# A change to a kernel

A Trainium2 kernel in raw Bass. Each change is traced through the code before it is run; then its result is given, and at the end why.

## The inputs

The reference program's inputs, by name, type and shape:

~~~text
L0_attn_x: float32 [2, 1024, 128]
L0_attn_W_qkv_v: float32 [32, 128]
L0_attn_W_qkv_u: float32 [384, 32]
L0_attn_W_o_v: float32 [32, 128]
L0_attn_W_o_u: float32 [128, 32]
L0_ffn_gate_w: float32 [128, 32]
L0_ffn_shared_gate_w: float32 [128, 256]
L0_ffn_shared_up_w: float32 [128, 256]
L0_ffn_shared_down_w: float32 [256, 128]
L0_ffn_routed_gate_w: float32 [32, 128, 256]
L0_ffn_routed_up_w: float32 [32, 128, 256]
L0_ffn_routed_down_w: float32 [32, 256, 128]
~~~

## The kernel

This version passes the check below. Parts that the changes do not touch are left out, as marked.

~~~python
from contextlib import ExitStack
import concourse.bass as bass
from concourse import mybir
F32 = mybir.dt.float32
BF16 = mybir.dt.bfloat16
I32 = mybir.dt.int32
U32 = mybir.dt.uint32
ALU = mybir.AluOpType
ACT = mybir.ActivationFunctionType
AX_X = mybir.AxisListType.X
P = 128
BANK = 512
TILES = 16
QUADS = TILES // 4
TOKENS = TILES * P
EXPERTS = 32
INNER = 256
WROW = 3 * INNER
SLOT_TILES = (TOKENS + EXPERTS * (P - 1)) // P
LAST_TILES = SLOT_TILES // 8 * 8
ROW = P + 4
NOWHERE = 4 * TOKENS
EPS = 1e-5
RSQRT_SEED = 0x5F3759DF
NEWTON_STEPS = 3
HEADS = 16
HD = 8
SEQ = 1024
GH = 4
GROUPS = 2 * HEADS // GH
UNITS = 2 * GROUPS
CHUNKS = SEQ // P
QW = 512
STEPS = CHUNKS * GH
AHEAD = 6
MBLOCKS = GH * QW // P
Q_OF_K = (3, 2, 1)
MROW = 96
SCALE = float(HD) ** -0.5
class Tally:
    def __init__(self, sem):
        self.sem, self.base, self.n = sem, 0, 0
    def done(self, ins):
        ins.then_inc(self.sem, 1)
        self.n += 1
        return self.base + self.n
ORDER = [(1, m) for m in range(AHEAD, MBLOCKS)] + [(2, m) for m in range(AHEAD)]
MAXIMA = [ORDER[2 * c:2 * c + 2] for c in range(CHUNKS)]
def ring_signals(n, j, r):
    tiles_per_ffn = len(range(r % 4, SLOT_TILES, 4))
    return 16 * n * tiles_per_ffn + 4 * (j - r % 4)
def at_least(eng, sem, value):
    if not isinstance(value, int) or value > 0:
        eng.wait_ge(sem, value)
def build(nc, x_in, w_qkv_v, w_qkv_ut, w_o_v, w_o_ut, gate_w, sh_gate, sh_up, sh_down, r_gate, r_up, r_down, out):
    x_view = x_in.rearrange("b (t p) h -> p (b t) h", p=P)
    out_view = out.rearrange("b (t p) h -> p (b t) h", p=P)
    with ExitStack() as ctx:
        def sb(name, shape, dt=F32):
            return ctx.enter_context(nc.sbuf_tensor(name, shape, dt))
        def sem(name):
            return ctx.enter_context(nc.semaphore(name))
        rows_dram = [nc.dram_tensor(f"rows{n}", (SLOT_TILES * P, ROW), F32, kind="Internal").ap() for n in range(2)]
        y_dram = [nc.dram_tensor(f"y{n}", (TOKENS, P), F32, kind="Internal").ap() for n in range(2)]
        q_dram = nc.dram_tensor("q_parts", (3, 2 * P // GH, GH * SEQ), BF16, kind="Internal").ap()
        k_dram = nc.dram_tensor("k_parts", (3, 2 * P, SEQ), BF16, kind="Internal").ap()
        pair = [ctx.enter_context(nc.psum_tensor(f"pair{i}", [P, 2 * BANK], F32)) for i in range(2)]
        bank = [pair[i // 2][:, i % 2 * BANK:(i % 2 + 1) * BANK] for i in range(4)]
        bank += [ctx.enter_context(nc.psum_tensor(f"bank{i}", [P, BANK], F32))[:, :] for i in range(4, 8)]
        w_exp = sb("w_exp", [P, EXPERTS * WROW])
# ... lines 71 to 84 left out
        before = sb("before", [P, P], BF16)
        onesb = sb("onesb", [P, P], BF16)
        iota_i = sb("iota_i", [P, EXPERTS], I32)
        rev = sb("rev", [P, EXPERTS])
        slot_tile_i = sb("slot_tile_i", [P, 1], I32)
        slot_tile = sb("slot_tile", [P, 1])
        zeros = sb("zeros", [P, EXPERTS])
        empty_row = sb("empty_row", [P, ROW])
# ... lines 93 to 98 left out
        shift = sb("shift", [P, TILES])
        top = sb("top", [P, TILES])
        rtop = sb("rtop", [P, TILES])
        escore = sb("escore", [P, TILES])
        score = sb("score", [P, TILES])
        count_i = sb("count_i", [P, EXPERTS], I32)
        slots_of = sb("slots_of", [P, EXPERTS])
        slots_to = sb("slots_to", [P, EXPERTS])
        base_e = sb("base_e", [P, EXPERTS])
        below = sb("below", [P, EXPERTS])
        eid = sb("eid", [P, 1])
        slot_f = sb("slot_f", [P, TILES])
        slot_i = sb("slot_i", [P, TILES], I32)
        woff = sb("woff", [1, P], I32)
        xe = [sb(f"xe{i}", [P, ROW]) for i in range(4)]
        xeT = [sb(f"xeT{i}", [P, P]) for i in range(2)]
# ... lines 115 to 120 left out
        hT_sb = [arena[:, 7 * BANK + i * INNER:7 * BANK + (i + 1) * INNER] for i in range(2)]
# ... lines 122 to 128 left out
        place = flat2[:, 1024:1536].rearrange("p (t e) -> p t e", e=EXPERTS)
# ... lines 130 to 147 left out
        prefilled = [sem(f"prefilled{n}") for n in range(2)]
# ... lines 149 to 166 left out
        slots_ready = sem("slots_ready")
# ... lines 168 to 173 left out
        xe_loaded = [sem(f"xe_loaded{i}") for i in range(4)]
        xeT_ps = sem("xeT_ps")
# ... lines 176 to 182 left out
        y_done = sem("y_done")
        ids_done = sem("ids_done")
# ... lines 185 to 225 left out
        def _(sp):
            for g in range(QUADS):
                sp.dma_start(xres[:, quad(g), :], x_view[:, quad(g), :]).then_inc(x_loaded[g], 16)
            for dst, src in ((gate_sb[:, :], gate_w), (w_sh[:, 0:INNER], sh_gate), (w_sh[:, INNER:2 * INNER], sh_up),
                             (w_sh[:, 2 * INNER:].rearrange("p (c h) -> p c h", c=2), sh_down.rearrange("(c p) h -> p c h", p=P)),
                             (wv_sb[:, :], w_qkv_v), (wut_sb[:, :], w_qkv_ut), (wov_sb[:, :], w_o_v), (wout_sb[:, :], w_o_ut)):
                sp.dma_start(dst, src).then_inc(small_loaded, 16)
            sp.wait_ge(consts_ready, 1)
            def prefill(n):
                sp.dma_start(rows_dram[n].rearrange("(j p) r -> p j r", p=P),
                             empty_row[:, :].unsqueeze(1).broadcast_to([P, SLOT_TILES, ROW])).then_inc(prefilled[n], 16)
            prefill(0)
            w3 = w_exp[:, :].rearrange("p (e w) -> p e w", w=WROW)
            step = EXPERTS // 4
            for e in range(0, EXPERTS, step):
                sp.dma_start(w3[:, e:e + step, 0:INNER], r_gate[e:e + step].rearrange("e h i -> h e i")).then_inc(experts_loaded, 16)
                sp.dma_start(w3[:, e:e + step, INNER:2 * INNER], r_up[e:e + step].rearrange("e h i -> h e i")).then_inc(experts_loaded, 16)
                for c in range(2):
                    sp.dma_start(w3[:, e:e + step, 2 * INNER + c * P:2 * INNER + (c + 1) * P],
                                 r_down[e:e + step, c * P:(c + 1) * P, :].rearrange("e p h -> p e h")).then_inc(experts_loaded, 16)
            def ffn(n):
                sp.wait_ge(scattered, 16 * TILES * (n + 1))
                def load(j, r):
                    at_least(sp, xeT_ps, n * SLOT_TILES + j - 3)
                    at_least(sp, ids_done, n * SLOT_TILES + j - 3)
                    sp.dma_start(xe[r][:, :], rows_dram[n][bass.ds(j * P, P), :]).then_inc(xe_loaded[r], 16)
                for r in range(4):
                    load(r, r)
                with sp.Fori(1, SLOT_TILES // 4) as k:
                    for r in range(4):
                        load(4 * k + r, r)
                for j in range(SLOT_TILES // 4 * 4, SLOT_TILES):
                    load(j, j % 4)
                for i in range(4):
                    sp.wait_ge(y_stored[i], ring_signals(n + 1, i, i))
                y_view = y_dram[n].rearrange("(t p) h -> p t h", p=P)
                for g in range(QUADS):
                    sp.dma_start(y_back[:, quad(g), :], y_view[:, quad(g), :]).then_inc(y_loaded[g], 16)
            def attention():
                def store_parts(i):
                    b, half = i // 4, i % 2
                    sp.wait_ge(part2_sb, i + 1)
                    if i // 2 % 2:
                        sp.dma_start(k_dram[:, b * P:(b + 1) * P, half * QW:(half + 1) * QW].rearrange("c p t -> p c t"),
                                     part_sb[i % 4]).then_inc(parts_stored[i % 4], 16)
                    else:
                        for c in range(3):
                            dst = q_dram[c, b * P // GH:(b + 1) * P // GH, half * GH * QW:(half + 1) * GH * QW]
                            sp.dma_start(dst.rearrange("r (h t) -> r h t", t=QW), part_sb[i % 4][:, c, :])\
                                .then_inc(parts_stored[i % 4], 16)
                def load_stacks(g, r):
                    row = 0
                    for part, n in enumerate(Q_OF_K):
                        rows = slice(row, row + n * HD)
                        row += n * HD
                        q = q_dram[0:n, bass.ds(g * HD, HD), :]
                        k = k_dram[part, bass.ds(g * GH * HD, GH * HD), :].rearrange("(d h) t -> d (h t)", h=GH)
                        sp.dma_start(q_stack[r][rows, :, :, :].rearrange("p a h t -> p (a h t)"), q).then_inc(stack_loaded[r], 16)
                        sp.dma_start(k_stack[r][rows, :, :].rearrange("p h t -> p (h t)"),
                                     k.unsqueeze(0).broadcast_to([n, HD, GH * SEQ])).then_inc(stack_loaded[r], 16)
                def load_m(u):
                    half, r = u[1] % 2, u[1] // 2 % 2
                    sp.wait_ge(mT_ready, u[0] + 1)
                    for c in range(3):
                        dst = q_stack[r][MROW + c:MROW + c + 1, half, :, :].rearrange("o h t -> o (h t)")
                        src = mT[c * MBLOCKS:(c + 1) * MBLOCKS, :]
                        sp.dma_start(dst, src).then_inc(m_loaded[half], 16)
                for i in range(4):
                    store_parts(i)
                sp.wait_ge(stacks_cleared, 1)
                for i in range(4):
                    sp.wait_ge(parts_stored[i], 16 * part_stores(i))
                load_stacks(0, 0)
                load_stacks(1, 1)
                for i in range(4, 8):
                    store_parts(i)
                for i in range(4):
                    sp.wait_ge(parts_stored[i], 32 * part_stores(i))
                load_m((0, 0))
                with sp.Fori(0, GROUPS // 2 - 1) as k:
                    for s in range(4):
                        load_m((4 * k + s + 1, s + 1))
                        if s % 2:
                            sp.wait_ge(pv_done, CHUNKS * (4 * k + s + 1))
                            load_stacks(2 * k + s // 2 + 2, s // 2)
                for s in range(3):
                    load_m((UNITS - 4 + s + 1, s + 1))
# ... lines 313 to 316 left out
            for g in range(QUADS):
                sp.wait_ge(out_ready, g + 1)
                sp.dma_start(out_view[:, quad(g), :], xres[:, quad(g), :]).then_inc(stored, 16)
            sp.wait_ge(stored, 16 * QUADS)
        @block.gpsimd
        def _(pool):
            own = Tally(pool_own)
            nc.gpsimd.memset(empty_row[:, 0:P], 0.0)
            nc.gpsimd.memset(empty_row[:, P:ROW].bitcast(I32), NOWHERE).then_inc(consts_ready, 1)
            nc.gpsimd.memset(identf[:, :], 0.0)
            nc.gpsimd.memset(identb[:, :], 0.0)
            nc.gpsimd.memset(before[:, :], 1.0)
            nc.gpsimd.memset(onesb[:, :], 1.0)
            nc.gpsimd.memset(zeros[:, :], 0.0)
            nc.gpsimd.iota(xn[:, :, P:ROW].bitcast(I32), pattern=[[P, TILES], [0, 4]], base=0, channel_multiplier=1)
            nc.gpsimd.iota(slot_tile_i[:, :], pattern=[[0, 1]], base=0, channel_multiplier=1)
            w = own.done(nc.gpsimd.iota(iota_i[:, :], pattern=[[-1, EXPERTS]], base=EXPERTS, channel_multiplier=0))
            pool.wait_ge(pool_own, w)
            nc.gpsimd.affine_select(out=identf[:, :], in_=identf[:, :], compare_op=ALU.not_equal, fill=1.0,
                                    base=0, pattern=[[-1, P]], channel_multiplier=1)
            nc.gpsimd.affine_select(out=identb[:, :], in_=identb[:, :], compare_op=ALU.not_equal, fill=1.0,
                                    base=0, pattern=[[-1, P]], channel_multiplier=1)
            nc.gpsimd.affine_select(out=before[:, :], in_=before[:, :], compare_op=ALU.is_gt, fill=0.0,
                                    base=0, pattern=[[1, P]], channel_multiplier=-1)
            nc.gpsimd.tensor_copy(slot_tile[:, :], slot_tile_i[:, :])
            nc.gpsimd.tensor_copy(rev[:, :], iota_i[:, :]).then_inc(consts_ready, 1)
            for i in range(2):
                nc.gpsimd.memset(q_stack[i][:, :, :, :].bitcast(F32), 0.0)
                nc.gpsimd.memset(k_stack[i][0:MROW, :, :].bitcast(F32), 0.0)
            pool.wait_ge(pool_own, own.done(nc.gpsimd.memset(v_all[:, :, :], 1.0)))
            for i in range(2):
                w = own.done(nc.gpsimd.memset(k_stack[i][MROW:P, :, :], 1.0))
            pool.wait_ge(pool_own, w)
            pool.sem_inc(stacks_cleared, 1)
            def ffn(n):
                pool.wait_ge(prefilled[n], 16)
                for t in range(TILES):
                    if t % 4 == 0:
                        pool.wait_ge(slots_ready, n * QUADS + t // 4 + 1)
                    nc.gpsimd.indirect_dma_start(
                        rows_dram[n], bass.IndirectOffsetOnAxis(slot_i[:, t:t + 1].bitcast(U32), 0),
                        xn[:, t, :], None).then_inc(scattered, 16)
                def store(j, r):
                    pool.wait_ge(y_done, n * SLOT_TILES + j + 1)
                    pool.sem_inc(stores_begun, 1)
                    nc.gpsimd.indirect_dma_start(
                        y_dram[n], bass.IndirectOffsetOnAxis(slot_token[:, r:r + 1].bitcast(U32), 0),
                        yb[r % 4][:, :], None, bounds_check=TOKENS - 1, oob_is_err=False).then_inc(y_stored[r % 4], 16)
                with pool.Fori(0, SLOT_TILES // 8) as k:
                    for r in range(8):
                        store(8 * k + r, r)
                for j in range(LAST_TILES, SLOT_TILES):
                    store(j, j % 8)
            def attention():
                pool.wait_ge(xn_ready, QUADS + 1)
                nc.gpsimd.memset(mpart[:, :, :], 0.0)
                for i in range(2):
                    last = nc.gpsimd.memset(arena2[:, i], 0.0)
                pool.wait_ge(pool_own, own.done(last))
                def values(g, r):
                    src = v_all[:, bass.ds(g, 1), :].rearrange("p o (c h d) -> p (o c) h d", c=CHUNKS, h=GH)
                    nc.gpsimd.tensor_copy(v_grp[r][:, :, :, 0:HD + 1], src).then_inc(vgrp_ready, 1)
                def m_parts(u, half):
                    pool.wait_ge(smax_read, MBLOCKS * (u + 1))
                    at_least(pool, mT_ps, u)
                    m = rowmax[half][:, :]
                    zero = zeros[:, 0:MBLOCKS]
                    pool.wait_ge(pool_own, own.done(nc.gpsimd.tensor_tensor(mpart[:, 0, :], zero, m, ALU.subtract)))
                    pool.wait_ge(pool_own, own.done(nc.gpsimd.tensor_tensor(mrest[:, :], m, mpart[:, 0, :], ALU.add)))
                    pool.wait_ge(pool_own, own.done(nc.gpsimd.tensor_tensor(mpart[:, 1, :], zero, mrest[:, :], ALU.subtract)))
                    pool.wait_ge(pool_own, own.done(nc.gpsimd.tensor_tensor(mrest[:, :], mrest[:, :], mpart[:, 1, :], ALU.add)))
                    nc.gpsimd.tensor_tensor(mpart[:, 2, :], zero, mrest[:, :], ALU.subtract).then_inc(mparts_ready, 1)
                def rest(i):
                    pool.wait_ge(part0_sb, i + 1)
                    nc.gpsimd.tensor_tensor(rest_sb[i % 2], rest_sb[i % 2], part_sb[i % 4][:, 0, :],
                                            ALU.subtract).then_inc(rest_pool_ready, 1)
                def part2(i):
                    pool.wait_ge(part1_sb, i + 1)
                    nc.gpsimd.tensor_tensor(part_sb[i % 4][:, 2, :], rest_sb[i % 2], part_sb[i % 4][:, 1, :],
                                            ALU.subtract).then_inc(part2_sb, 1)
                for i in range(4):
                    part2(i)
                pool.wait_ge(v_sb, 2)
                values(0, 0)
                values(1, 1)
                for i in (4, 6):
                    rest(i)
                    rest(i + 1)
                    part2(i)
                    part2(i + 1)
                m_parts(0, 0)
                pool.wait_ge(v_act_sb, 2)
                per = 16
                start = own.n
                with pool.Fori(0, GROUPS // 2 - 1) as k:
                    own.base, own.n = start + k * per, 0
                    for s in range(4):
                        m_parts(4 * k + s + 1, (s + 1) % 2)
                        if s % 2:
                            pool.wait_ge(pv_done, 8 * (4 * k + s + 1))
                            values(2 * k + s // 2 + 2, s // 2)
                    assert own.n == per
                own.base, own.n = 0, start + per * (GROUPS // 2 - 1)
                for s in range(3):
                    m_parts(UNITS - 4 + s + 1, (s + 1) % 2)
# ... lines 422 to 425 left out
        def _(act):
            def xnT_out(use, g, b):
                act.wait_ge(xnT_ps, use * QUADS + g + 1)
                nc.scalar.activation(xnT[:, g * BANK:(g + 1) * BANK], b, ACT.Copy).then_inc(xnT_ready, 1)
            def transposed(use, first=0, last=QUADS):
                act.wait_ge(rstd_ready, (1, 2 + first // 2, 4)[use])
                for g in range(first, last + 1):
                    if g < last:
# ... lines 434 to 438 left out
            def ffn(n):
                transposed(2 * n, first=n * (QUADS - 1))
                act.wait_ge(top_ready, n + 1)
                nc.scalar.activation(escore[:, :], top[:, :], ACT.Exp, scale=-1.0).then_inc(escore_ready, 1)
                for i in range(2 * QUADS):
                    act.wait_ge(shg_ps, 8 * n + i + 1)
                    at_least(act, shh_sb, 8 * n + i - 1)
                    nc.scalar.activation(silu_sb[i % 2], bank[5 * (i % 2)][:, :], ACT.Silu).then_inc(shsilu_sb, 1)
                base = n * SLOT_TILES
                def x_out(j, r):
                    act.wait_ge(xeT_ps, base + j + 1)
                    at_least(act, gu_ps, base + j - 1)
                    nc.scalar.activation(xeT[r % 2][:, :], bank[5 + r % 2][:, 0:P], ACT.Copy).then_inc(xeT_sb, 1)
                def silu(j, r):
                    act.wait_ge(gu_ps, base + j + 1)
                    at_least(act, h_done, base + j - 1)
                    nc.scalar.activation(silu_sb[r % 2][:, 0:INNER], bank[r % 2][:, 0:INNER], ACT.Silu).then_inc(silu_done, 1)
                def y_out(j, r):
                    act.wait_ge(y_ps, base + j + 1)
                    at_least(act, y_stored[r % 4], ring_signals(n, j, r))
                    nc.scalar.activation(yb[r % 4][:, :], bank[(4, 7)[r % 2]][:, 0:P], ACT.Copy).then_inc(y_done, 1)
                act.wait_ge(shh_sb, 8 * (n + 1))
                x_out(0, 0)
                def turn(j, r):
                    if not isinstance(j, int) or j + 1 < SLOT_TILES:
                        x_out(j + 1, r + 1)
                    silu(j, r)
                    if not isinstance(j, int) or j >= 3:
                        y_out(j - 3, r + 5)
                for j in range(8):
                    turn(j, j)
                with act.Fori(1, SLOT_TILES // 8) as k:
                    for r in range(8):
                        turn(8 * k + r, r)
                for j in range(LAST_TILES, SLOT_TILES):
                    turn(j, j)
                for j in range(SLOT_TILES - 3, SLOT_TILES):
                    y_out(j, j)
            def attention():
                act.wait_ge(weights_ps, 1)
                for part in range(2):
                    nc.scalar.activation(w_qkv[:, part * P:(part + 1) * P].rearrange("p (g d h) -> p g h d", g=HEADS // GH, h=GH),
                                         bank[7][:, part * P:(part + 1) * P].rearrange("p (g h d) -> p g h d", h=GH, d=HD), ACT.Copy)
# ... lines 482 to 520 left out
                def yT_out(g):
                    act.wait_ge(yT_ps, g + 1)
                    nc.scalar.activation(xnT[:, g * BANK:(g + 1) * BANK], bank[3], ACT.Copy).then_inc(yT_ready, 1)
# ... lines 524 to 540 left out
                def sums_out(u):
                    act.wait_ge(pv_done, CHUNKS * (u + 1))
                    at_least(act, o_ps, u)
                    nc.scalar.activation(oT[:, :], bank[6], ACT.Copy).then_inc(oT_ready, 1)
# ... lines 545 to 562 left out
        def _(dve):
            own = Tally(dve_own)
            def after(ins):
                dve.wait_ge(dve_own, own.done(ins))
            def add_projection(g):
                rows = xres[:, quad(g), :]
                dve.wait_ge(proj_ps, g + 1)
                return nc.vector.tensor_tensor(rows, rows, bank[7].rearrange("p (t h) -> p t h", h=P), ALU.add)\
                    .then_inc(proj_added, 1)
# ... lines 572 to 588 left out
            def rows(g, n):
                for t in range(4 * g, 4 * g + n):
                    ins = nc.vector.tensor_scalar(xn_tile(t), xres[:, t, :], mv[:, t, 0:1], rstd[:, t:t + 1],
                                                  ALU.subtract, ALU.mult)
                ins.then_inc(xn_ready, 1)
            def normalize(use, first=0, last=QUADS):
                if use == 2:
                    first = QUADS - 1
                    add_projection(first)
                    dve.wait_ge(proj_added, QUADS)
                    statistics(first, QUADS)
                elif use:
                    for g in range(first, last):
                        x = xres[:, quad(g), :]
                        dve.wait_ge(y_loaded[g], 16 * ((use + 1) // 2))
                        ins = nc.vector.scalar_tensor_tensor(out=x, in0=y_back[:, quad(g), :], scalar=0.5, in1=x,
                                                             op0=ALU.mult, op1=ALU.add)
                        if use == 3:
                            ins.then_inc(out_ready, 1)
                    if use == 3:
                        return
                    after(ins)
                    statistics(first, last)
                else:
                    for g in range(QUADS):
                        dve.wait_ge(x_loaded[g], 16)
                        statistics(g, g + 1)
                inverse_std(first, last)
                tiles = slice(4 * first, 4 * last)
                nc.vector.scalar_tensor_tensor(out=shift[:, tiles], in0=mv[:, tiles, 0], scalar=-1.0, in1=rstd[:, tiles],
                                               op0=ALU.mult, op1=ALU.mult).then_inc(rstd_ready, 1)
                for g in range(first, last):
                    rows(g, 3)
            def ffn(n):
# ... lines 623 to 633 left out
                after(nc.vector.tensor_reduce(rtop[:, :], cand, AX_X, ALU.max))
                nc.vector.tensor_tensor(onehot3, rev3, wide(rtop[:, :]), ALU.is_equal).then_inc(onehot_ready, 1)
                def sh_product(i):
                    dve.wait_ge(shsilu_sb, 8 * n + i + 1)
                    at_least(dve, shy_ps, 4 * n + i // 2 - 1)
                    nc.vector.tensor_tensor(h_sh[i // 2 % 2][i % 2], bank[1 + 5 * (i % 2)][:, :], silu_sb[i % 2],
                                            ALU.mult).then_inc(shh_sb, 1)
                def sh_add(q):
                    dve.wait_ge(shy_ps, 4 * n + q + 1)
                    nc.vector.scalar_tensor_tensor(out=xres[:, quad(q), :], in0=bank[7].rearrange("p (t h) -> p t h", h=P),
                                                   scalar=0.5, in1=xres[:, quad(q), :], op0=ALU.mult, op1=ALU.add)\
                        .then_inc(shy_added, 1)
                dve.wait_ge(escore_ready, n + 1)
                after(nc.vector.tensor_scalar(escore[:, :], escore[:, :], 1.0, None, ALU.add))
                after(nc.vector.reciprocal(score[:, :], escore[:, :]))
                sh_product(0)
                after(nc.vector.tensor_tensor(xn[:, :, 0:P], xn[:, :, 0:P], score[:, :].unsqueeze(2).broadcast_to([P, TILES, P]), ALU.mult))
                dve.wait_ge(ranks_ready, n + 1)
                count = bank[4][:, 0:EXPERTS]
                after(nc.vector.tensor_scalar(count_i[:, :], count, float(P - 1), None, ALU.add))
                after(nc.vector.tensor_scalar(count_i[:, :], count_i[:, :], 7, 7, ALU.logical_shift_right, ALU.logical_shift_left))
                after(nc.vector.tensor_copy(slots_of[:, :], count_i[:, :]))
                after(nc.vector.tensor_tensor_scan(slots_to[:, :], slots_of[:, :], zeros[:, :], 0.0, ALU.add, ALU.add))
                after(nc.vector.tensor_tensor(base_e[:, :], slots_to[:, :], slots_of[:, :], ALU.subtract))
                ranks = bank[3].rearrange("p (t e) -> p t e", e=EXPERTS)
                for g in range(QUADS):
                    q = quad(g)
                    after(nc.vector.tensor_tensor(place[:, q], ranks[:, q], base_e[:, :].unsqueeze(1).broadcast_to([P, 4, EXPERTS]),
                                                  ALU.add))
                    after(nc.vector.tensor_tensor(place[:, q], place[:, q], onehot3[:, q], ALU.mult))
                    after(nc.vector.tensor_reduce(slot_f[:, q], place[:, q], AX_X, ALU.add))
                    nc.vector.tensor_copy(slot_i[:, q], slot_f[:, q]).then_inc(slots_ready, 1)
                    if g < 3:
                        sh_product(g + 1)
                after(nc.vector.tensor_scalar(below[:, :], slots_to[:, :], 1.0 / P, None, ALU.mult))
                after(nc.vector.tensor_scalar(below[:, :], below[:, :], slot_tile[:, 0:1], None, ALU.is_le))
                after(nc.vector.tensor_reduce(eid[:, :], below[:, :], AX_X, ALU.add))
                nc.vector.tensor_scalar(eid[:, :], eid[:, :], float(EXPERTS - 1), float(WROW), ALU.min, ALU.mult).then_inc(eid_ready, 1)
                sh_add(0)
                sh_product(4)
                dve.wait_ge(eid_row, n + 1)
                nc.vector.tensor_copy(woff[:, :], bank[4][0:1, P:2 * P]).then_inc(woff_ready, 1)
                sh_product(5)
                sh_add(1)
                sh_product(6)
                sh_product(7)
                sh_add(2)
                sh_add(3)
                base = n * SLOT_TILES
                def hT_out(j, r):
                    dve.wait_ge(hT_ps, base + j + 1)
                    at_least(dve, y_ps, base + j - 1)
                    nc.vector.tensor_copy(hT_sb[r % 2], bank[2 + r % 2][:, 0:INNER]).then_inc(hT_done, 1)
                def product(j, r):
                    dve.wait_ge(silu_done, base + j + 1)
                    at_least(dve, hT_ps, base + j - 1)
                    nc.vector.tensor_tensor(h_sb[r % 2], bank[r % 2][:, INNER:2 * INNER], silu_sb[r % 2][:, 0:INNER],
                                            ALU.mult).then_inc(h_done, 1)
                def ids(j, r):
                    dve.wait_ge(xe_loaded[r % 4], ring_signals(n, j, r) + 16)
                    at_least(dve, y_stored[r % 4], ring_signals(n, j, r) - 16)
                    nc.vector.tensor_copy(slot_token[:, r % 8:r % 8 + 1], xe[r % 4][:, P:P + 1].bitcast(I32)).then_inc(ids_done, 1)
                def turn(j, r):
                    product(j, r)
                    if not isinstance(j, int) or j >= 2:
                        hT_out(j - 2, r)
                    if not isinstance(j, int) or j + 1 < SLOT_TILES:
                        ids(j + 1, r + 1)
                ids(0, 0)
                for j in range(8):
                    turn(j, j)
                with dve.Fori(1, SLOT_TILES // 8) as k:
                    for r in range(8):
                        turn(8 * k + r, r)
                for j in range(LAST_TILES, SLOT_TILES):
                    turn(j, j)
                for j in range(SLOT_TILES - 2, SLOT_TILES):
                    hT_out(j, j)
            def attention():
                normalize(1, 0, 2)
                for i in range(4):
                    dve.wait_ge(part0_sb, i + 1)
                    at_least(dve, part2_sb, i - 1)
                    nc.vector.tensor_tensor(rest_sb[i % 2], bank[4 + i % 4][:, :], part_sb[i % 4][:, 0, :],
                                            ALU.subtract).then_inc(rest_ready, 1)
                dve.wait_ge(stacks_cleared, 1)
                for i in range(2):
# ... lines 721 to 726 left out
                def row_max(u, m):
                    i = MBLOCKS * u[0] + m
                    dve.wait_ge(smax_ps, i + 1)
                    at_least(dve, mparts_ready, u[0] - 1)
                    nc.vector.tensor_reduce(rowmax[u[1] % 2][:, m:m + 1], pair[m % 2][:, :], AX_X, ALU.max).then_inc(smax_read, 1)
                def store_norm(u, b, g, half):
                    dve.wait_ge(o_ps, u + 1)
# ... lines 734 to 748 left out
                def residual(g):
                    add_projection(g)
                    dve.wait_ge(proj_added, g + 1)
                    statistics(g, g + 1)
# ... lines 753 to 787 left out
        def _(pe):
# ... lines 789 to 807 left out
            def ffn(n):
# ... lines 809 to 817 left out
                def sh_up(i):
                    q, c = i // 2, i % 2
                    at_least(pe, shh_sb, 8 * n + i - 1)
                    for part, b in ((0, bank[5 * c]), (INNER, bank[1 + 5 * c])):
                        ins = nc.tensor.matmul(b[:, :], w_sh[:, part + c * P:part + (c + 1) * P], xnT[:, q * BANK:(q + 1) * BANK],
                                               start=True, stop=True)
                    ins.then_inc(shg_ps, 1)
                def sh_down(q):
                    pe.wait_ge(shh_sb, 8 * n + 2 * q + 2)
                    at_least(pe, shy_added, 4 * n + q)
                    for t in range(4):
                        for c in range(2):
                            ins = nc.tensor.matmul(bank[7][:, t * P:(t + 1) * P], h_sh[q % 2][c][:, t * P:(t + 1) * P],
                                                   w_sh[:, 2 * INNER + c * P:2 * INNER + (c + 1) * P], start=(c == 0), stop=(c == 1))
                    ins.then_inc(shy_ps, 1)
# ... lines 833 to 846 left out
                pe.wait_ge(eid_ready, n + 1)
                nc.tensor.matmul(bank[4][0:1, P:2 * P], eid[:, :], identf[:, :], start=True, stop=True).then_inc(eid_row, 1)
                sh_up(4)
                sh_up(5)
                sh_down(1)
                sh_up(6)
                sh_up(7)
                sh_down(2)
                sh_down(3)
                base = n * SLOT_TILES
                def x_transpose(j, r):
                    pe.wait_ge(xe_loaded[r % 4], ring_signals(n, j, r) + 16)
                    at_least(pe, xeT_sb, base + j - 1)
                    nc.tensor.transpose(bank[5 + r % 2][:, 0:P], xe[r % 4][:, 0:P], identf[:, :]).then_inc(xeT_ps, 1)
                def weights_of(j, count):
                    _, starts = nc.values_load_multi_w_load_instructions(
                        woff[0:1, bass.ds(j, count)], engines=(mybir.EngineType.PE,), min_val=0, max_val=(EXPERTS - 1) * WROW,
                        skip_runtime_bounds_check_because="VectorE takes the minimum of the expert's number and the last one's")
                    return starts
                def gate_up(j, r, e):
                    pe.wait_ge(xeT_sb, base + j + 1)
                    at_least(pe, h_done, base + j - 1)
                    nc.tensor.matmul(bank[r % 2][:, :], xeT[r % 2][:, :], w_exp[:, bass.ds(e, 2 * INNER)],
                                     start=True, stop=True).then_inc(gu_ps, 1)
                def h_transpose(j, r):
                    pe.wait_ge(h_done, base + j + 1)
                    at_least(pe, hT_done, base + j - 1)
                    for c in range(2):
                        ins = nc.tensor.transpose(bank[2 + r % 2][:, c * P:(c + 1) * P], h_sb[r % 2][:, c * P:(c + 1) * P], identf[:, :])
                    ins.then_inc(hT_ps, 1)
                def down(j, r, e):
                    pe.wait_ge(hT_done, base + j + 1)
                    at_least(pe, y_done, base + j - 1)
                    for c in range(2):
                        ins = nc.tensor.matmul(bank[(4, 7)[r % 2]][:, 0:P], hT_sb[r % 2][:, c * P:(c + 1) * P],
                                               w_exp[:, bass.ds(e + 2 * INNER + c * P, P)], start=(c == 0), stop=(c == 1))
                    ins.then_inc(y_ps, 1)
                pe.wait_ge(woff_ready, n + 1)
                pe.wait_ge(experts_loaded, 16 * 16)
                pe.wait_ge(shy_added, 4 * (n + 1))
                def turn(j, r, e_down, e_next):
                    if e_down is not None or j == 2:
                        h_transpose(j - 2, (r - 2) % 8)
                    if e_down is not None:
                        down(j - 3, (r - 3) % 8, e_down)
                    if not isinstance(j, int) or j + 2 < SLOT_TILES:
                        x_transpose(j + 2, (r + 2) % 8)
                    gate_up(j + 1, (r + 1) % 8, e_next)
                e = weights_of(0, 8)
                x_transpose(0, 0)
                x_transpose(1, 1)
                gate_up(0, 0, e[0])
                for j in range(7):
                    turn(j, j, e[j - 3] if j >= 3 else None, e[j + 1])
                with pe.Fori(1, SLOT_TILES // 8) as k:
                    e = weights_of(8 * k - 4, 12)
                    for i in range(8):
                        turn(8 * k + i - 1, i - 1, e[i], e[i + 4])
                e = weights_of(LAST_TILES - 4, SLOT_TILES - LAST_TILES + 4)
                for i in range(SLOT_TILES - LAST_TILES):
                    turn(LAST_TILES + i - 1, i - 1, e[i], e[i + 4])
                for j in range(SLOT_TILES - 4, SLOT_TILES):
                    if j + 1 < SLOT_TILES:
                        h_transpose(j + 1, j + 1)
                    down(j, j, e[j - LAST_TILES + 4])
            def attention():
                pe.wait_ge(y_done, SLOT_TILES)
                nc.tensor.matmul(bank[7][:, 0:3 * P], wv_sb[:, :], wut_sb[:, :], start=True, stop=True)
                nc.tensor.matmul(bank[7][:, 3 * P:4 * P], wov_sb[:, :], wout_sb[:, :], start=True, stop=True).then_inc(weights_ps, 1)
                def sequence_rows(b):
                    for g in (2 * b, 2 * b + 1):
                        at_least(pe, xnT_ready, QUADS + g - 1)
                        transpose_rows(1, g, bank[g % 2])
                def project_qk(i):
# ... lines 921 to 923 left out
                    nc.tensor.matmul(bank[4 + i % 4][:, :], w_qkv[:, qk * P:(qk + 1) * P],
                                     xnT[:, (2 * b + half) * BANK:(2 * b + half + 1) * BANK], start=True, stop=True).then_inc(qk_ps, 1)
                def project_v(i):
                    for c in range(4):
# ... lines 928 to 996 left out
                def next_norm(g):
                    at_least(pe, yT_ready, QUADS - 1)
                    pe.wait_ge(xnT_ready, 2 * QUADS + g)
                    transpose_rows(2, g, bank[3])
# ... lines 1001 to 1007 left out
                    def values_before(c):
                        if c:
                            weigh(u, s, c - 1)
                        elif not first:
                            weigh(u - 1, s - 1 + 4, CHUNKS - 1)
# ... lines 1013 to 1065 left out
_ORDER = ["x", "w_qkv_v", "w_qkv_ut", "w_o_v", "w_o_ut", "gate_w", "sh_gate", "sh_up", "sh_down", "r_gate", "r_up", "r_down"]
def kernel(L0_attn_x, L0_attn_W_qkv_v, L0_attn_W_qkv_u, L0_attn_W_o_v, L0_attn_W_o_u, L0_ffn_gate_w,
# ... lines 1068 to 1077 left out
    for name, a in zip(_ORDER, arrays):
        a = np.ascontiguousarray(a)
        given[f"in_{name}"] = a
        args.append(nc.dram_tensor(f"in_{name}", a.shape, mybir.dt.from_np(a.dtype), kind="ExternalInput").ap())
    out = nc.dram_tensor("out", given["in_x"].shape, F32, kind="ExternalOutput").ap()
# ... lines 1083 to 1085 left out
~~~

## The check

Each version is built for the chip and then run in the instruction-level simulator with its race detector on. The run must end, and the outputs must be finite and agree with the reference within bounds. A version can fail by a data race, a semaphore race, a deadlock, NaN or inf, wrong values, a read of memory that it has not written, or a refusal by the build. The simulator fills memory that was never written with NaN and refuses most reads of bytes that still belong to an earlier tile. The race detector takes semaphore waits and drains, with what follows from them, as order. Queue order serves between TensorE's matmuls and transposes, except in the row-tile case below; on another engine it does not order a compute instruction's write after an earlier compute instruction's read, whatever the distance. It also counts as data races, when nothing orders them, two engines on one PSUM bank and 32-partition quadrant, reads included; two matmuls from different row tiles of one tiling mode into one bank and quadrant; and two Pool instructions in which different Q7 cores both read or both write the same 16 partitions, the cores being counted from each operand's start partition. A wait on an engine's compute instruction covers its earlier compute instructions. Most reads of SBUF or PSUM bytes last written under another tensor's name are refused, padding included.

## Change 1, to the kernel above

~~~diff
--- before.py
+++ after.py
@@ -16,8 +16,10 @@
 EXPERTS = 32
 INNER = 256
 WROW = 3 * INNER
-SLOT_TILES = (TOKENS + EXPERTS * (P - 1)) // P
-LAST_TILES = SLOT_TILES // 8 * 8
+PAGE = P // 2
+TURNS = EXPERTS
+SLOTS = 2 * TURNS * PAGE
+assert (TOKENS - 1) // PAGE <= TURNS
 ROW = P + 4
 NOWHERE = 4 * TOKENS
 EPS = 1e-5
@@ -47,7 +49,7 @@
 ORDER = [(1, m) for m in range(AHEAD, MBLOCKS)] + [(2, m) for m in range(AHEAD)]
 MAXIMA = [ORDER[2 * c:2 * c + 2] for c in range(CHUNKS)]
 def ring_signals(n, j, r):
-    tiles_per_ffn = len(range(r % 4, SLOT_TILES, 4))
+    tiles_per_ffn = len(range(r % 4, TURNS, 4))
     return 16 * n * tiles_per_ffn + 4 * (j - r % 4)
 def at_least(eng, sem, value):
     if not isinstance(value, int) or value > 0:
@@ -60,7 +62,7 @@
             return ctx.enter_context(nc.sbuf_tensor(name, shape, dt))
         def sem(name):
             return ctx.enter_context(nc.semaphore(name))
-        rows_dram = [nc.dram_tensor(f"rows{n}", (SLOT_TILES * P, ROW), F32, kind="Internal").ap() for n in range(2)]
+        rows_dram = [nc.dram_tensor(f"rows{n}", (SLOTS, ROW), F32, kind="Internal").ap() for n in range(2)]
         y_dram = [nc.dram_tensor(f"y{n}", (TOKENS, P), F32, kind="Internal").ap() for n in range(2)]
         q_dram = nc.dram_tensor("q_parts", (3, 2 * P // GH, GH * SEQ), BF16, kind="Internal").ap()
         k_dram = nc.dram_tensor("k_parts", (3, 2 * P, SEQ), BF16, kind="Internal").ap()
@@ -102,8 +104,9 @@
         escore = sb("escore", [P, TILES])
         score = sb("score", [P, TILES])
         count_i = sb("count_i", [P, EXPERTS], I32)
-        slots_of = sb("slots_of", [P, EXPERTS])
-        slots_to = sb("slots_to", [P, EXPERTS])
+        spare_to = sb("spare_to", [P, EXPERTS + 1])
+        spare_at = sb("spare_at", [P, EXPERTS])
+        first_slot = sb("first_slot", [P, TILES])
         base_e = sb("base_e", [P, EXPERTS])
         below = sb("below", [P, EXPERTS])
         eid = sb("eid", [P, 1])
@@ -233,7 +236,7 @@
             sp.wait_ge(consts_ready, 1)
             def prefill(n):
                 sp.dma_start(rows_dram[n].rearrange("(j p) r -> p j r", p=P),
-                             empty_row[:, :].unsqueeze(1).broadcast_to([P, SLOT_TILES, ROW])).then_inc(prefilled[n], 16)
+                             empty_row[:, :].unsqueeze(1).broadcast_to([P, TURNS, ROW])).then_inc(prefilled[n], 16)
             prefill(0)
             w3 = w_exp[:, :].rearrange("p (e w) -> p e w", w=WROW)
             step = EXPERTS // 4
@@ -246,16 +249,14 @@
             def ffn(n):
                 sp.wait_ge(scattered, 16 * TILES * (n + 1))
                 def load(j, r):
-                    at_least(sp, xeT_ps, n * SLOT_TILES + j - 3)
-                    at_least(sp, ids_done, n * SLOT_TILES + j - 3)
-                    sp.dma_start(xe[r][:, :], rows_dram[n][bass.ds(j * P, P), :]).then_inc(xe_loaded[r], 16)
+                    at_least(sp, xeT_ps, n * TURNS + j - 3)
+                    at_least(sp, ids_done, n * TURNS + j - 3)
+                    sp.dma_start(xe[r][:, :], rows_dram[n].rearrange("(s q) r -> s q r", s=2)[:, bass.ds(j * PAGE, PAGE), :]).then_inc(xe_loaded[r], 16)
                 for r in range(4):
                     load(r, r)
-                with sp.Fori(1, SLOT_TILES // 4) as k:
+                with sp.Fori(1, TURNS // 4) as k:
                     for r in range(4):
                         load(4 * k + r, r)
-                for j in range(SLOT_TILES // 4 * 4, SLOT_TILES):
-                    load(j, j % 4)
                 for i in range(4):
                     sp.wait_ge(y_stored[i], ring_signals(n + 1, i, i))
                 y_view = y_dram[n].rearrange("(t p) h -> p t h", p=P)
@@ -328,8 +329,9 @@
             nc.gpsimd.memset(before[:, :], 1.0)
             nc.gpsimd.memset(onesb[:, :], 1.0)
             nc.gpsimd.memset(zeros[:, :], 0.0)
+            nc.gpsimd.memset(spare_to[:, 0:1], 0.0)
             nc.gpsimd.iota(xn[:, :, P:ROW].bitcast(I32), pattern=[[P, TILES], [0, 4]], base=0, channel_multiplier=1)
-            nc.gpsimd.iota(slot_tile_i[:, :], pattern=[[0, 1]], base=0, channel_multiplier=1)
+            nc.gpsimd.iota(slot_tile_i[:, :], pattern=[[0, 1]], base=0, channel_multiplier=PAGE)
             w = own.done(nc.gpsimd.iota(iota_i[:, :], pattern=[[-1, EXPERTS]], base=EXPERTS, channel_multiplier=0))
             pool.wait_ge(pool_own, w)
             nc.gpsimd.affine_select(out=identf[:, :], in_=identf[:, :], compare_op=ALU.not_equal, fill=1.0,
@@ -357,16 +359,14 @@
                         rows_dram[n], bass.IndirectOffsetOnAxis(slot_i[:, t:t + 1].bitcast(U32), 0),
                         xn[:, t, :], None).then_inc(scattered, 16)
                 def store(j, r):
-                    pool.wait_ge(y_done, n * SLOT_TILES + j + 1)
+                    pool.wait_ge(y_done, n * TURNS + j + 1)
                     pool.sem_inc(stores_begun, 1)
                     nc.gpsimd.indirect_dma_start(
                         y_dram[n], bass.IndirectOffsetOnAxis(slot_token[:, r:r + 1].bitcast(U32), 0),
                         yb[r % 4][:, :], None, bounds_check=TOKENS - 1, oob_is_err=False).then_inc(y_stored[r % 4], 16)
-                with pool.Fori(0, SLOT_TILES // 8) as k:
+                with pool.Fori(0, TURNS // 8) as k:
                     for r in range(8):
                         store(8 * k + r, r)
-                for j in range(LAST_TILES, SLOT_TILES):
-                    store(j, j % 8)
             def attention():
                 pool.wait_ge(xn_ready, QUADS + 1)
                 nc.gpsimd.memset(mpart[:, :, :], 0.0)
@@ -444,7 +444,7 @@
                     act.wait_ge(shg_ps, 8 * n + i + 1)
                     at_least(act, shh_sb, 8 * n + i - 1)
                     nc.scalar.activation(silu_sb[i % 2], bank[5 * (i % 2)][:, :], ACT.Silu).then_inc(shsilu_sb, 1)
-                base = n * SLOT_TILES
+                base = n * TURNS
                 def x_out(j, r):
                     act.wait_ge(xeT_ps, base + j + 1)
                     at_least(act, gu_ps, base + j - 1)
@@ -460,19 +460,19 @@
                 act.wait_ge(shh_sb, 8 * (n + 1))
                 x_out(0, 0)
                 def turn(j, r):
-                    if not isinstance(j, int) or j + 1 < SLOT_TILES:
+                    if not isinstance(j, int) or j + 1 < TURNS:
                         x_out(j + 1, r + 1)
                     silu(j, r)
                     if not isinstance(j, int) or j >= 3:
                         y_out(j - 3, r + 5)
                 for j in range(8):
                     turn(j, j)
-                with act.Fori(1, SLOT_TILES // 8) as k:
+                with act.Fori(1, TURNS // 8 - 1) as k:
                     for r in range(8):
                         turn(8 * k + r, r)
-                for j in range(LAST_TILES, SLOT_TILES):
+                for j in range(TURNS - 8, TURNS):
                     turn(j, j)
-                for j in range(SLOT_TILES - 3, SLOT_TILES):
+                for j in range(TURNS - 3, TURNS):
                     y_out(j, j)
             def attention():
                 act.wait_ge(weights_ps, 1)
@@ -648,25 +648,27 @@
                 after(nc.vector.reciprocal(score[:, :], escore[:, :]))
                 sh_product(0)
                 after(nc.vector.tensor_tensor(xn[:, :, 0:P], xn[:, :, 0:P], score[:, :].unsqueeze(2).broadcast_to([P, TILES, P]), ALU.mult))
+                after(nc.vector.tensor_scalar(first_slot[:, :], rtop[:, :], float(-PAGE), float(SLOTS), ALU.mult, ALU.add))
+                after(nc.vector.tensor_scalar(spare_at[:, :], rev[:, :], float(PAGE), float(-SLOTS - PAGE), ALU.mult, ALU.add))
                 dve.wait_ge(ranks_ready, n + 1)
                 count = bank[4][:, 0:EXPERTS]
-                after(nc.vector.tensor_scalar(count_i[:, :], count, float(P - 1), None, ALU.add))
-                after(nc.vector.tensor_scalar(count_i[:, :], count_i[:, :], 7, 7, ALU.logical_shift_right, ALU.logical_shift_left))
-                after(nc.vector.tensor_copy(slots_of[:, :], count_i[:, :]))
-                after(nc.vector.tensor_tensor_scan(slots_to[:, :], slots_of[:, :], zeros[:, :], 0.0, ALU.add, ALU.add))
-                after(nc.vector.tensor_tensor(base_e[:, :], slots_to[:, :], slots_of[:, :], ALU.subtract))
+                after(nc.vector.tensor_scalar(count_i[:, :], count, -1.0, 0.0, ALU.add, ALU.max))
+                after(nc.vector.tensor_scalar(count_i[:, :], count_i[:, :], 6, 6, ALU.logical_shift_right, ALU.logical_shift_left))
+                after(nc.vector.tensor_tensor_scan(spare_to[:, 1:EXPERTS + 1], count_i[:, :], zeros[:, :], 0.0, ALU.add, ALU.add))
+                after(nc.vector.tensor_tensor(base_e[:, :], spare_to[:, 0:EXPERTS], spare_at[:, :], ALU.add))
                 ranks = bank[3].rearrange("p (t e) -> p t e", e=EXPERTS)
                 for g in range(QUADS):
                     q = quad(g)
-                    after(nc.vector.tensor_tensor(place[:, q], ranks[:, q], base_e[:, :].unsqueeze(1).broadcast_to([P, 4, EXPERTS]),
-                                                  ALU.add))
+                    after(nc.vector.scalar_tensor_tensor(out=place[:, q], in0=ranks[:, q], scalar=float(PAGE),
+                                                         in1=base_e[:, :].unsqueeze(1).broadcast_to([P, 4, EXPERTS]),
+                                                         op0=ALU.is_ge, op1=ALU.mult))
+                    after(nc.vector.tensor_tensor(place[:, q], ranks[:, q], place[:, q], ALU.add))
                     after(nc.vector.tensor_tensor(place[:, q], place[:, q], onehot3[:, q], ALU.mult))
                     after(nc.vector.tensor_reduce(slot_f[:, q], place[:, q], AX_X, ALU.add))
-                    nc.vector.tensor_copy(slot_i[:, q], slot_f[:, q]).then_inc(slots_ready, 1)
+                    nc.vector.tensor_tensor(slot_i[:, q], slot_f[:, q], first_slot[:, q], ALU.add).then_inc(slots_ready, 1)
                     if g < 3:
                         sh_product(g + 1)
-                after(nc.vector.tensor_scalar(below[:, :], slots_to[:, :], 1.0 / P, None, ALU.mult))
-                after(nc.vector.tensor_scalar(below[:, :], below[:, :], slot_tile[:, 0:1], None, ALU.is_le))
+                after(nc.vector.tensor_scalar(below[:, :], spare_to[:, 1:EXPERTS + 1], slot_tile[:, 0:1], None, ALU.is_le))
                 after(nc.vector.tensor_reduce(eid[:, :], below[:, :], AX_X, ALU.add))
                 nc.vector.tensor_scalar(eid[:, :], eid[:, :], float(EXPERTS - 1), float(WROW), ALU.min, ALU.mult).then_inc(eid_ready, 1)
                 sh_add(0)
@@ -679,7 +681,7 @@
                 sh_product(7)
                 sh_add(2)
                 sh_add(3)
-                base = n * SLOT_TILES
+                base = n * TURNS
                 def hT_out(j, r):
                     dve.wait_ge(hT_ps, base + j + 1)
                     at_least(dve, y_ps, base + j - 1)
@@ -697,17 +699,17 @@
                     product(j, r)
                     if not isinstance(j, int) or j >= 2:
                         hT_out(j - 2, r)
-                    if not isinstance(j, int) or j + 1 < SLOT_TILES:
+                    if not isinstance(j, int) or j + 1 < TURNS:
                         ids(j + 1, r + 1)
                 ids(0, 0)
                 for j in range(8):
                     turn(j, j)
-                with dve.Fori(1, SLOT_TILES // 8) as k:
+                with dve.Fori(1, TURNS // 8 - 1) as k:
                     for r in range(8):
                         turn(8 * k + r, r)
-                for j in range(LAST_TILES, SLOT_TILES):
+                for j in range(TURNS - 8, TURNS):
                     turn(j, j)
-                for j in range(SLOT_TILES - 2, SLOT_TILES):
+                for j in range(TURNS - 2, TURNS):
                     hT_out(j, j)
             def attention():
                 normalize(1, 0, 2)
@@ -853,7 +855,7 @@
                 sh_up(7)
                 sh_down(2)
                 sh_down(3)
-                base = n * SLOT_TILES
+                base = n * TURNS
                 def x_transpose(j, r):
                     pe.wait_ge(xe_loaded[r % 4], ring_signals(n, j, r) + 16)
                     at_least(pe, xeT_sb, base + j - 1)
@@ -866,7 +868,9 @@
                 def gate_up(j, r, e):
                     pe.wait_ge(xeT_sb, base + j + 1)
                     at_least(pe, h_done, base + j - 1)
-                    nc.tensor.matmul(bank[r % 2][:, :], xeT[r % 2][:, :], w_exp[:, bass.ds(e, 2 * INNER)],
+                    nc.tensor.matmul(bank[r % 2][0:PAGE, :], xeT[r % 2][:, 0:PAGE], w_exp[:, bass.ds(e, 2 * INNER)],
+                                     start=True, stop=True)
+                    nc.tensor.matmul(bank[r % 2][PAGE:P, :], xeT[r % 2][:, PAGE:P], w_exp[:, j * WROW:j * WROW + 2 * INNER],
                                      start=True, stop=True).then_inc(gu_ps, 1)
                 def h_transpose(j, r):
                     pe.wait_ge(h_done, base + j + 1)
@@ -878,39 +882,39 @@
                     pe.wait_ge(hT_done, base + j + 1)
                     at_least(pe, y_done, base + j - 1)
                     for c in range(2):
-                        ins = nc.tensor.matmul(bank[(4, 7)[r % 2]][:, 0:P], hT_sb[r % 2][:, c * P:(c + 1) * P],
-                                               w_exp[:, bass.ds(e + 2 * INNER + c * P, P)], start=(c == 0), stop=(c == 1))
+                        at = 2 * INNER + c * P
+                        nc.tensor.matmul(bank[(4, 7)[r % 2]][0:PAGE, 0:P], hT_sb[r % 2][:, c * P:c * P + PAGE],
+                                         w_exp[:, bass.ds(e + at, P)], start=(c == 0), stop=(c == 1))
+                        ins = nc.tensor.matmul(bank[(4, 7)[r % 2]][PAGE:P, 0:P], hT_sb[r % 2][:, c * P + PAGE:(c + 1) * P],
+                                               w_exp[:, j * WROW + at:j * WROW + at + P], start=(c == 0), stop=(c == 1))
                     ins.then_inc(y_ps, 1)
                 pe.wait_ge(woff_ready, n + 1)
                 pe.wait_ge(experts_loaded, 16 * 16)
                 pe.wait_ge(shy_added, 4 * (n + 1))
-                def turn(j, r, e_down, e_next):
-                    if e_down is not None or j == 2:
-                        h_transpose(j - 2, (r - 2) % 8)
-                    if e_down is not None:
-                        down(j - 3, (r - 3) % 8, e_down)
-                    if not isinstance(j, int) or j + 2 < SLOT_TILES:
-                        x_transpose(j + 2, (r + 2) % 8)
-                    gate_up(j + 1, (r + 1) % 8, e_next)
+                def turn(j, e_down, e_next):
+                    if j >= 2:
+                        h_transpose(j - 2, j - 2)
+                    if j + 2 < TURNS:
+                        x_transpose(j + 2, j + 2)
+                    if j >= 3:
+                        down(j - 3, j - 3, e_down)
+                    gate_up(j + 1, j + 1, e_next)
                 e = weights_of(0, 8)
                 x_transpose(0, 0)
                 x_transpose(1, 1)
                 gate_up(0, 0, e[0])
                 for j in range(7):
-                    turn(j, j, e[j - 3] if j >= 3 else None, e[j + 1])
-                with pe.Fori(1, SLOT_TILES // 8) as k:
-                    e = weights_of(8 * k - 4, 12)
+                    turn(j, e[j - 3] if j >= 3 else None, e[j + 1])
+                for first in range(8, TURNS, 8):
+                    e = weights_of(first - 4, 12)
                     for i in range(8):
-                        turn(8 * k + i - 1, i - 1, e[i], e[i + 4])
-                e = weights_of(LAST_TILES - 4, SLOT_TILES - LAST_TILES + 4)
-                for i in range(SLOT_TILES - LAST_TILES):
-                    turn(LAST_TILES + i - 1, i - 1, e[i], e[i + 4])
-                for j in range(SLOT_TILES - 4, SLOT_TILES):
-                    if j + 1 < SLOT_TILES:
+                        turn(first + i - 1, e[i], e[i + 4])
+                for j in range(TURNS - 4, TURNS):
+                    if j + 1 < TURNS:
                         h_transpose(j + 1, j + 1)
-                    down(j, j, e[j - LAST_TILES + 4])
+                    down(j, j, e[j - TURNS + 12])
             def attention():
-                pe.wait_ge(y_done, SLOT_TILES)
+                pe.wait_ge(y_done, TURNS)
                 nc.tensor.matmul(bank[7][:, 0:3 * P], wv_sb[:, :], wut_sb[:, :], start=True, stop=True)
                 nc.tensor.matmul(bank[7][:, 3 * P:4 * P], wov_sb[:, :], wout_sb[:, :], start=True, stop=True).then_inc(weights_ps, 1)
                 def sequence_rows(b):
~~~

### Trace

1. The diff, in order.
   - Constants: PAGE 64, TURNS 32, SLOTS 4096. SLOT_TILES (6112 // 128 = 47) and LAST_TILES (40) go.
   - `ring_signals` counts TURNS. `rows_dram` becomes 4096 rows.
   - `slots_of`, `slots_to` become `spare_to` [P,33], `spare_at` [P,32], `first_slot` [P,16].
   - SP: prefill width, a two-part source for `load`, loop ends.
   - Pool: a memset of `spare_to[:, 0:1]`, `slot_tile_i` stepped by 64, the store loop.
   - ACT: `base`, loop ends.
   - DVE: slot arithmetic, `below`, loop ends.
   - PE: `gate_up` and `down` split into partition halves of banks 0, 1, 4, 7; `turn` reordered; Python loops with `weights_of`.

2. Constants and prefill. 4096 rows viewed "(j p) r" with p=128 give j=32, which equals `[P, TURNS, ROW]`. `(2048-1)//64` is 31, at most 32, so the assert holds. `ring_signals`: each ring index gets 8 tiles per ffn; for n=1, j=5, r=5 it gives 128+4*(5-1)=144, one earlier store in the second ffn.

3. Does `load` fetch the right rows? Viewed "(s q) r", s=0 is rows 0..2047 and s=1 is rows 2048..4095. Turn j fetches 64j..64j+63 into partitions 0-63 and 2048+64j onwards into 64-127. The source is [2,64,132], the destination [128,132]; the retained `load_stacks` passes a `[n, HD, ...]` source to an `n*HD`-row destination likewise. The dynamic offset sits in a DRAM dimension. Every row was prefilled before the scatter, and `scattered` is awaited. The SP loop runs k=1..7, tiles 4..31, so no tail is needed.

4. Slot arithmetic. `rev` is 32-e and `rtop` is the chosen expert's value.
   - `first_slot` = 4096-64*(32-e) = 2048+64e, the home page of expert e.
   - `spare_at` = 64*(32-e)-4160 = -2112-64e. A rank of at least 64 ends at rank+spare_to[e]-64; a smaller rank ends at first_slot+rank.
   - Counts: 0 gives max(-1,0)=0; 64 gives 63>>6=0; 65 gives one page; 129 gives two, for 65 spare rows.
   - Total spare pages are at most 31, so no spare slot reaches 2048. Slots are unique. All values are small integers, exact in fp32, and negative intermediates stay in fp32 `place` and `slot_f`.

5. Operand legality there. `scalar_tensor_tensor` takes `ranks` from PSUM bank 3 and `base_e` from SBUF: one PSUM tensor input. The following add also has one. The scan now reads int32 `count_i` directly. The Trainium skill's VectorE page says integer operands are converted to fp32 internally, exact below 2^24, so the sums are right. The slot write takes two fp32 inputs and converts to int32 on output, as the removed `tensor_copy` did.

6. Who writes `spare_to[:, 0:1]`? Pool's memset precedes the iota whose `own.done` gives w; `pool.wait_ge(pool_own, w)` then precedes the copy that raises `consts_ready` to 2. That same chain publishes `rev` and `zeros`. The DVE wait itself is in left-out lines. The zero column is never overwritten: the scan writes 1:33.

7. DVE hazards. `first_slot`, `spare_at`, `spare_to`, `base_e` are each wrapped in `after`. The last read of `first_slot` is the slot write, which carries only `slots_ready`. Could ffn 1 overwrite it unordered? The later `after(...below...)` waits on a newer DVE instruction and so covers it. The three in-place `place` operations are all inside `after`.

8. `below`: partition p counts experts with spare_to[e+1] <= 64p, which is the owner of spare page p. Unused pages are clamped to 31 and hold zero rows whose token is 8192; the store's `bounds_check` discards them. Home expert j matches the static `j*WROW` for partitions 64-127.

9. Split matmuls. For `gate_up`, the stationary operand is 128 x 64, outputs start at partitions 0 and 64, and N=512 fills one bank. Is the second `start` destructive? The Trainium skill's PSUM page states that on trn2 the clear covers the bank only on quadrants written; quadrants 0-1 and 2-3 are disjoint. In `down`, the order A start, B start, A add, B add therefore keeps both sums. Both halves use K=128 from partition 0, hence the same row tile and different column tiles. Output starts of 0 and 64 are allowed column positions on the TensorE page. The increments sit on the last matmul, and that page states matmuls complete in program order; `silu` and `y_out` thus wait for both halves.

10. Weight indices. First load: e[j] is tile j; j=0..6 reaches gate_up(7). With first=8, e begins at tile 4: turn(7) uses e[0] for down(4), e[4] for gate_up(8). With first=24, e begins at 20 and turn(30) does down(27), gate_up(31) with e[11]. The tail uses e[j-20] for j=28..31. Reads of `woff` stop at 31. The load results per build rise from three sets to four per ffn; how the builder holds registers is not printed, so no verdict comes from it.

11. Does moving `x_transpose` before `down` deadlock? Take turn j=10.
   - x_transpose(12) needs tile 12 loaded: nine transposes and nine ids. ids(8) is in DVE turn 7, behind hT_out(5), whose needs are h_transpose(5) and down(3), both issued.
   - It also needs x_out(10), in ACT turn 9, after y_out(5); down(5) was issued in PE turn 8.
   - down(7) needs hT_out(7), in DVE turn 9 after product(9); that needs silu(9), after x_out(10). gate_up(9) and x_transpose(10) are issued.
   - gate_up(11) needs x_out(11), behind y_out(6); down(6) was issued in turn 9. It also needs product(9).
   No cycle appears.

12. The ends. ACT: 0..7, then k=1,2 covers 8..23, then 24..31; turn 31 skips x_out and the tail does y_out 29..31. DVE likewise, with hT_out 30, 31 last. Pool stores 4*8=32. PE's tail issues h_transpose 29, 30, 31 each before the down of the preceding tile; hT_out(29) needs product(31), available from gate_up(31). All bases use 32n, including `y_done` in attention.

13. Buffer reuse. gate_up(j+1) waits `h_done` for product(j-1), the last reader of that bank, before the first half's write. x_out waits `gu_ps`, which follows both reads of `xeT`; hT_out waits `y_ps` for all four reads of `hT_sb`. Space grows by 324-256=68 bytes per partition plus any padding, too small to sum.

14. Weighing. No fault is found in arithmetic, order or counts. The riskiest new access is the two-half accumulation in banks 4 and 7, closed by the quadrant-wise clear and `ins.then_inc(y_ps, 1)` on the last matmul. What remains is builder behaviour: the int32 scan input, the two-part DMA source and the PE's register loads. The forecast is a pass.

Verdict before the run: it passes the check (chance of passing: 82 in 100).

### Result

The version passed the check. It also gave the right result on a Trainium2 chip.

## Why change 1 passed

A near version deadlocked:

~~~text
DeadlockException: Deadlock detected!
simulate(): machine quiescent with 5 timeline(s) still parked — deadlock:
  Core 0: ACT waits for PE, PE waits for DVE, DVE waits for ACT.
  The program has branches, so an instruction said to be still to come may never run.
  Core 0: ACT is stuck at I-1077 (EventSemaphore, just before kernel.py:451): xeT_ps (Sem139) is 32 and must be >= 33. PE I-8877 (Matmult, kernel.py:858) would add 1, but comes 1700 instructions after I-6114, where PE is stuck; 31 more instructions would add to it.
[cut]
~~~

From that version to this one:

~~~diff
--- before.py
+++ after.py
@@ -468,7 +468,9 @@
                 for j in range(8):
                     turn(j, j)
-                with act.Fori(1, TURNS // 8) as k:
+                with act.Fori(1, TURNS // 8 - 1) as k:
                     for r in range(8):
                         turn(8 * k + r, r)
+                for j in range(TURNS - 8, TURNS):
+                    turn(j, j)
                 for j in range(TURNS - 3, TURNS):
                     y_out(j, j)
@@ -703,7 +705,9 @@
                 for j in range(8):
                     turn(j, j)
-                with dve.Fori(1, TURNS // 8) as k:
+                with dve.Fori(1, TURNS // 8 - 1) as k:
                     for r in range(8):
                         turn(8 * k + r, r)
+                for j in range(TURNS - 8, TURNS):
+                    turn(j, j)
                 for j in range(TURNS - 2, TURNS):
                     hT_out(j, j)
~~~

The easiest place to break was the end of the ring loops on ScalarE and VectorE. With TURNS = 32, `Fori(1, TURNS // 8)` would cover tiles 8 to 31. Inside it `j` is not an int, so `if not isinstance(j, int) or j + 1 < TURNS:` always lets the next tile through, and turn 31 asks for tile 32. The old 47 tiles had a Python tail, 40 to 46, where the guard worked.

The near version ran that way. Its ACT sat in `x_out(32)`, whose `act.wait_ge(xeT_ps, base + j + 1)` is the message's "is 32 and must be >= 33". PE makes 32 `x_transpose` calls per ffn, so the next increment, I-8877, lies beyond I-6114, where PE is stuck. `silu(31)` stood behind that wait; DVE was then likely at `product(31)` and PE likely at `down(29)`, waiting for `hT_out(29)`. For these two the printed message gives only the engine cycle and the number of PE's instruction, I-6114.

`Fori(1, TURNS // 8 - 1)` plus `for j in range(TURNS - 8, TURNS):` makes 24 to 31 ints again, so turn 31 skips `x_out(32)`, and on DVE `ids(32)`, which would want 144 on `xe_loaded[0]` when ffn 0 gives 128. The ids half alone was not run. The rule comes from the code: each wait needs an increment that does not lie behind it.

The trace in hindsight. The forecast was right. Step 12 decided it: it counted 0 to 7, 8 to 23, 24 to 31 and saw that "turn 31 skips x_out", the point where the near version hung; step 11 covered the steady state. Step 7 has one slip without effect: only two of its three `place` operations are in place, as the first reads `ranks` and `base_e`; all three are inside `after`, as it says. Step 14 ranked the split matmuls as riskiest, though the near version broke at the loop ends. The result settles the open doubts of steps 10 and 14 for this kernel: the int32 scan input, the two-part DMA source and the four `weights_of` calls per ffn build and give right values, on the chip too. Step 6 left the VectorE wait on `consts_ready` to lines that are left out.

To carry over. When a tile count becomes a multiple of the unroll, check whether the last tile now falls inside a register loop where a guard written for Python ints no longer stops the request for the tile after it.
